# A change to a kernel

A Trainium2 kernel in raw Bass. Each change is traced through the code before it is run; then its result is given, and at the end why.

## The inputs

From the reference program:

~~~python
kernel_name = 'mk_adaln_d1_jaxref_r4_e501ff'
_drawn_inputs = setup_inputs
def setup_inputs(seed: int=0):
    np.random.seed(seed)
    _w = jnp.asarray
    def _L0_attn_setup():
        import jax, jax.numpy as jnp
        import numpy as np
        N_HEAD = 16
        key = jax.random.key(seed)
        k1, k2, k3 = jax.random.split(key, 3)
        B, T, C = (4, 512, 512)
        x = jax.random.normal(k1, (B, T, C), dtype=jnp.float32)
        W_attn = jax.random.normal(k2, (3 * C, C), dtype=jnp.float32) * 0.02
        W_proj = jax.random.normal(k3, (C, C), dtype=jnp.float32) * 0.02
        return {'x': x, 'W_attn': W_attn, 'W_proj': W_proj}
    _L0_attn_in = _L0_attn_setup()
    def _L0_ffn_setup():
        import jax, jax.numpy as jnp
        import numpy as np
        B, P = (32, 64)
        DIMS = [512, 1024, 1024, 512]
        key = jax.random.key(seed)
        ks = jax.random.split(key, 7)
        def lin(k, fan_out, fan_in):
            s = 1.0 / np.sqrt(fan_in)
            return jax.random.uniform(k, (fan_out, fan_in), jnp.float32, -s, s)
        return {'classifier_input': jax.random.normal(ks[0], (B, P, DIMS[0]), jnp.float32), 'W1': lin(ks[1], DIMS[1], DIMS[0]), 'b1': jax.random.uniform(ks[2], (DIMS[1],), jnp.float32, -0.02, 0.02), 'W2': lin(ks[3], DIMS[2], DIMS[1]), 'b2': jax.random.uniform(ks[4], (DIMS[2],), jnp.float32, -0.02, 0.02), 'W3': lin(ks[5], DIMS[3], DIMS[2]), 'b3': jax.random.uniform(ks[6], (DIMS[3],), jnp.float32, -0.02, 0.02)}
    _L0_ffn_in = _L0_ffn_setup()
    _L0_c = _w((lambda *s: np.random.randn(*s).astype(np.float32) * 0.05)(8, 512))
    _L0_wmod = _w((lambda *s: np.random.randn(*s).astype(np.float32) * 0.05)(512, 6 * 512) * 512 ** (-0.5))
    _d = {'L0_attn_x': _L0_attn_in['x'], 'L0_attn_W_attn': _L0_attn_in['W_attn'], 'L0_attn_W_proj': _L0_attn_in['W_proj'], 'L0_ffn_W1': _L0_ffn_in['W1'], 'L0_ffn_b1': _L0_ffn_in['b1'], 'L0_ffn_W2': _L0_ffn_in['W2'], 'L0_ffn_b2': _L0_ffn_in['b2'], 'L0_ffn_W3': _L0_ffn_in['W3'], 'L0_ffn_b3': _L0_ffn_in['b3'], 'L0_c': _L0_c, 'L0_wmod': _L0_wmod}
    _x0 = _d['L0_attn_x']
    _d['L0_attn_x'] = jax.random.normal(jax.random.fold_in(jax.random.key(seed), 1), (8, 512, 512), dtype=_x0.dtype)
    del _x0
    return _d
def setup_inputs(seed=0):
    import zlib
    import numpy as np
    out = dict(_drawn_inputs(seed))
    spreads = {}
    factors = {'L0_attn_W_attn': 8.0,
     'L0_attn_W_proj': 8.0,
     'L0_ffn_W1': 10.56,
     'L0_ffn_b1': 64.0,
     'L0_ffn_b2': 64.0,
     'L0_ffn_b3': 63.723,
     'L0_ffn_W2': 2.973}
    for name, (base, spread) in spreads.items():
        noise = np.random.default_rng([zlib.crc32(name.encode()), seed]).standard_normal(out[name].shape)
        drawn = base * np.exp(spread * noise) if base else spread * noise
        out[name] = jnp.asarray(drawn.astype(out[name].dtype))
    for name, factor in factors.items():
        out[name] = (out[name] * factor).astype(out[name].dtype)
    return out
~~~

## The kernel

This version passes the check below. Parts that the changes do not touch are left out, as marked.

~~~python
from contextlib import ExitStack
import concourse.bass as bass
from concourse import mybir
F32 = mybir.dt.float32
F32R = mybir.dt.float32r
F16 = mybir.dt.float16
BF16 = mybir.dt.bfloat16
ALU = mybir.AluOpType
ACT = mybir.ActivationFunctionType
AX = mybir.AxisListType
P = 128
B, T, C = 8, 512, 512
H, D = 16, 32
F = 1024
NC_ = C // P
NF = F // P
NT = T // P
PAIRS = H // 2
GROUPS = H // 4
UNITS = 5
# ... lines 21 to 24 left out
GATE_FLOOR = 0.25
VW = 3 * D + 1
TERMS = ((0, 0), (0, 1), (1, 0))
def f32(ap):
    return ap.bitcast(F32)
def wait_apart(engine, sem, value, held):
    engine.wait_ge(*held)
    engine.wait_ge(sem, value)
class Memory:
# ... lines 34 to 39 left out
    def sem(self, name):
        return self.ctx.enter_context(self.nc.semaphore(name))
def build(nc, x, wqkv_t, wproj_t, w1_t, b1_c, w2_t, b2_c, w3_t, b3, c_t, wmod, attn_dram, gate_dram, y_dram,
          y2_dram, x2_dram, out):
    with ExitStack() as ctx:
        mem = Memory(nc, ctx)
        ident = mem.sb("ident", [P, P])
# ... lines 47 to 53 left out
SHIFT, SCALE, GATE = range(3)
MOD_LOADS = [(3 * s + j, j) for s in range(2) for j in (SHIFT, SCALE)] + [(3 * s + GATE, s) for s in range(2)]
W_BLOCK = 2 * P
W_ORDER = [0, C, 2 * C, W_BLOCK, C + W_BLOCK, 2 * C + W_BLOCK]
BY_QUERY = ((0, 0, 3, 0), (1, 0, 2, 0), (1, 0, 0, 384), (2, 1, 3, 0), (3, 1, 2, 0), (3, 1, 0, 384),
            (4, 0, 1, 0), (4, 1, 1, 256))
BY_KEY = ((0, 0, 0, 0), (1, 0, 3, 0), (1, 0, 1, 128), (2, 1, 0, 0), (3, 1, 3, 0), (3, 1, 1, 128),
# ... lines 61 to 63 left out
def diagonals(bank, u, by_key):
    first = {t: col if by_key else col + P * t for u2, _, t, col in (BY_KEY if by_key else BY_QUERY) if u2 == u}
    if u in (0, 2):
        at = list(first.values())[0]
        return bank[:, at:at + P]
    if u == 4:
        at = 0 if by_key else P
        return bank[:].rearrange("p (h n) -> p h n", h=2)[:, :, at:at + P]
    at = min(first.values())
# ... lines 73 to 75 left out
TURN, QK, V = "turn", "qk", "v"
def qk(f):
    return [(QK, f, c) for c in range(NC_)]
# ... lines 79 to 81 left out
SEQUENCE = [(TURN, c) for c in range(NC_)] + qk(0) + qk(1) + qk(2) + qk(3) + values(0, 0) + values(0, 1) \
# ... lines 83 to 89 left out
SLOT_ORDER = [(NEXT_FROM + i) % PAIRS for i in range(PAIRS)]
WORK = {p: [[] for _ in range(UNITS)] for p in SLOT_ORDER}
# ... lines 92 to 96 left out
def last_item(item):
    return item[0] == TURN or item[-1] == (NC_ - 1 if item[0] == QK else 1)
def unit_of(item):
    return item if item[0] == TURN else item[:-1]
ORDER = [unit_of(i) for i in SEQUENCE if last_item(i)]
LIN = len(ORDER)
assert LIN % 2 == 0
def attention(nc, mem, x, wqkv_t, c_t, wmod, ident, mod_cols, attn_dram, gate_dram):
# ... lines 105 to 109 left out
    silu = mem.sb("silu", [P, NC_, B])
# ... lines 111 to 116 left out
    mod_now = mem.sb("mod_now", [P, 2 * NC_])
    full = mem.sb("full", [P, 2, T])
    h = mem.sb("h_parts", [P, 2, NC_, T], F32R)
    qk_parts = mem.sb("qk_parts", [P, 2, 2, 2, T], F32R)
    stack = [mem.sb(f"stack{g}", [P, 2, 4, T], F32R) for g in range(GROUPS // 2)]
    with ExitStack() as raw_ctx:
        raw = Memory(nc, raw_ctx).sb("wqkv_raw", [P, NC_, 3 * C])
    stack += [mem.sb(f"stack{g}", [P, 2, 4, T], F32R) for g in range(GROUPS // 2, GROUPS)]
# ... lines 125 to 127 left out
    with ExitStack() as gate_ctx:
        gmem = Memory(nc, gate_ctx)
        sign = gmem.sb("gate_sign", [B, 2, C])
        gates = gmem.sb("gates", [B, 2, C])
    prob = mem.sb("prob", [P, UNITS, 512])
    with ExitStack() as wm_ctx:
        wm = Memory(nc, wm_ctx).sb("wmod_sb", [P, 2, NC_, C])
# ... lines 135 to 138 left out
    o = mem.sb("o_rows", [P, 2, NT, P])
    score_bank, key_bank, lin_bank = mem.banks("score", 2), mem.banks("key_score", 2), mem.banks("lin", 2)
    o_bank, turn_bank = mem.banks("o_bank", 1)[0], mem.banks("turn", 1)[0]
# ... lines 142 to 155 stand in the diff
    key_done, prob_ready, lo_dve, lo_pool, pv_done, o_taken, o_scaled, consts, ones_ready = (
        mem.sem(n) for n in ("key_done", "prob_ready", "lo_dve", "lo_pool", "pv_done", "o_taken", "o_scaled",
                             "consts", "ones_ready"))
    o_out = [mem.sem(f"o_out{g}") for g in range(2)]
# ... lines 160 to 166 stand in the diff
    def w_block(tile, k):
        return tile[:, :, W_ORDER[k]:W_ORDER[k] + W_BLOCK]
    def w_ready(f):
        at = (f % 2) * C + f // 2 * P
        return 1 + max(k for k, first in enumerate(W_ORDER) if first <= at < first + W_BLOCK)
    def load_mod(engine, i):
        column, half = MOD_LOADS[i]
        engine.dma_start(wm[:, half], wmod.rearrange("(c p) n -> p c n", p=P)[:, :, column * C:(column + 1) * C])\
# ... lines 175 to 180 stand in the diff
        place = ORDER.index((V, g, t))
        return max([NT * o[1] + o[2] + 1 for i, o in enumerate(ORDER[:place]) if o[0] == V and (place - i) % 2 == 0],
                   default=0)
    def unit_no(b, p, u):
        return PAIRS * UNITS * b + UNITS * p + u
    def behind(b, p, lag, first):
        if p < lag:
            return None if first else (b - 1, p - lag + PAIRS)
        return (b, p - lag) if p - lag < PAIRS else None
    def work(b, p, u, more):
# ... lines 191 to 195 left out
        return late + [(b + 1 if p >= NEXT_FROM else b, item) for item in WORK[p][u]]
    def before_first():
        return [item for p in range(NEXT_FROM, PAIRS) for step in WORK[p] for item in step]
# ... lines 199 to 207 left out
    with nc.Block() as block:
        @block.sync
        def _(sp):
            def load_x(n):
                for t in range(NT):
# ... lines 213 to 224 stand in the diff
            for g in range(2):
                sp.sem_inc(o_out[g], 16)
            load_x(0)
# ... lines 228 to 246 stand in the diff
                        after_item(n, item)
                    done = behind(b, p, 4, first)
                    if u == 1 and done and done[1] % 2:
# ... lines 250 to 255 left out
            for g in range(2):
                sp.wait_ge(o_out[g], 16 + 16 * B * GROUPS // 2)
            sp.wait_ge(gates_out, 16)
        @block.gpsimd
        def _(pool):
            nc.gpsimd.memset(minus_half[:], -0.5).then_inc(consts, 1)
            nc.gpsimd.memset(ident[:], 0.0).then_inc(pool_step, 1)
            nc.gpsimd.memset(ident_bf[:], 0.0).then_inc(pool_step, 1)
            nc.gpsimd.memset(mask_qk[:], 0.0).then_inc(pool_step, 1)
            nc.gpsimd.memset(mask_kq[:], 0.0).then_inc(pool_step, 1)
            pool.wait_ge(consts, 1)
            pool.wait_ge(pool_step, 4)
            for m in (ident, ident_bf):
                nc.gpsimd.affine_select(out=m[:], in_=m[:], compare_op=ALU.not_equal, fill=1.0, base=0,
                                        pattern=[[-1, P]], channel_multiplier=1).then_inc(pool_step, 1)
            nc.gpsimd.affine_select(out=mask_qk[:], in_=mask_qk[:], compare_op=ALU.is_ge, fill=MASKED, base=0,
                                    pattern=[[-1, P]], channel_multiplier=1).then_inc(pool_step, 1)
            nc.gpsimd.affine_select(out=mask_kq[:], in_=mask_kq[:], compare_op=ALU.is_ge, fill=MASKED, base=0,
                                    pattern=[[1, P]], channel_multiplier=-1).then_inc(pool_step, 1)
            pool.sem_inc(lo_pool, len(LO_ON_POOL))
            pool.sem_inc(o_scaled, SCALED_CREDITS)
            def ones(g):
                pool.wait_ge(ones_ready, g + 1)
                nc.gpsimd.memset(f32(stack[g][3 * D:3 * D + 2, 1, :, :]), 1.0).then_inc(ones_ready, 1)
# ... lines 280 to 282 left out
            nc.gpsimd.memset(v[:, :, :, 3 * D:VW], 1.0).then_inc(ones_ready, 1)
            ones(0)
            pool.wait_ge(ones_ready, 2)
            inverse_deviation(0)
            def low_part(n, item):
# ... lines 288 to 294 stand in the diff
                g, t = item[1:3]
                hs = slice(g * H // 2, (g + 1) * H // 2)
                rest = full[:, ORDER.index((V, g, t)) % 2, 0:C // 2].rearrange("p (h d) -> p h d", d=D)
                pool.wait_ge(v_mid_ready, v_no(n, g, t) + 1)
                nc.gpsimd.tensor_tensor(v[:, t, hs, 0:D], rest, v[:, t, hs, 2 * D:3 * D], ALU.subtract)\
                    .then_inc(v_split, 1)
            for item in before_first():
                low_part(0, item)
# ... lines 303 to 313 stand in the diff
                        pool.wait_ge(prob_ready, KEY_CREDITS + unit_no(*key, u) + 1)
                        nc.gpsimd.tensor_tensor(prob_lo[:, key[1] % 2, u, :], prob[:, u, :],
                                                prob_hi[:, key[1] % 2, u, :], ALU.subtract).then_inc(lo_pool, 1)
                    done = behind(b, p, 4, first)
                    if u == 0 and done:
# ... lines 319 to 321 left out
                        if q % 2 == 0:
                            pool.wait_ge(o_out[g % 2], 16 + 16 * (GROUPS // 2 * n + g // 2))
                        nc.gpsimd.tensor_tensor(
                            o[:, g % 2, :, q % 2 * 2 * D:(q % 2 + 1) * 2 * D].rearrange("p t (h d) -> p t h d", h=2),
                            o_sum[:, q % 2], o_rcp[:, q % 2].to_broadcast([P, NT, 2, D]), ALU.mult)\
# ... lines 327 to 332 left out
        @block.scalar
        def _(act):
            act.dma_start(cc[:], c_t.rearrange("(c p) b -> p c b", p=P)).then_inc(c_in, 16)
            for i in range(2):
                load_mod(act, i)
            act.sem_inc(prob_ready, KEY_CREDITS)
            act.sem_inc(turn_taken, 1)
            act.sem_inc(max_in[PAIRS - 1], 32)
            def modulate(n, c):
                if c == 0:
# ... lines 343 to 351 stand in the diff
                nc.scalar.copy(qk_parts[:, f // 2 % 2, f % 2, 0, :], lin_bank_of((QK, f))[:]).then_inc(lin_act, 1)
            def v_high_parts(n, g, t):
                def heads(ap):
                    return ap.rearrange("p (h d) -> p h d", d=D)
                hs = slice(g * H // 2, (g + 1) * H // 2)
                nc.scalar.copy(v[:, t, hs, D:2 * D], heads(lin_bank_of((V, g, t))[:, 0:C // 2])).then_inc(lin_act, 1)
                act.wait_ge(lin_taken, LIN_CREDITS + lin_no(n, (V, g, t)) + 1)
                nc.scalar.copy(v[:, t, hs, 2 * D:3 * D], heads(full[:, ORDER.index((V, g, t)) % 2, 0:C // 2]))\
                    .then_inc(v_mid_ready, 1)
            def after_item(n, item, very_first=False):
                if not last_item(item):
                    return
                unit = unit_of(item)
                if item[0] == QK and item[1] % 2 == 0 and not (very_first and item[1] < 4):
                    g = item[1] // 2
                    act.wait_ge(stack_in[(g - 2) % GROUPS], 16 * STACK_DMAS * (n + 1 if g >= 2 else n))
                act.wait_ge(lin_done, lin_no(n, unit) + 1)
                if item[0] == TURN:
                    modulate(n, item[1])
                elif item[0] == QK:
                    qk_hi(item[1])
                else:
                    v_high_parts(n, item[1], item[2])
            def weights_high(k):
                act.wait_ge(raw_in[k], 16)
# ... lines 377 to 393 stand in the diff
                        bank = key_bank[(UNITS * q + u) % 2]
                        act.wait_ge(key_done, unit_no(n, q, u) + 1)
                        if u == 0:
                            act.wait_ge(pv_done, PV_CREDITS + H * n + 2 * (q - 2) + 2)
                        nc.scalar.activation(prob_hi[:, q % 2, u, :], bank[:], ACT.Exp, scale=SOFTMAX_SCALE,
                                             bias=P_SHIFT)
                        if u in LO_ON_DVE:
                            act.wait_ge(lo_dve, len(LO_ON_DVE) * (PAIRS * n + q) + LO_ON_DVE.index(u) + 1)
                        else:
                            act.wait_ge(lo_pool, len(LO_ON_POOL) * (PAIRS * n + q) + LO_ON_POOL.index(u) + 1)
                        nc.scalar.activation(prob[:, u, :], bank[:], ACT.Exp, scale=SOFTMAX_SCALE, bias=P_SHIFT)\
                            .then_inc(prob_ready, 1)
                    turned = behind(b, p, 1, first)
# ... lines 407 to 416 left out
        def _(dve):
            dve.sem_inc(lin_taken, LIN_CREDITS)
            dve.sem_inc(v_split, V_CREDITS)
            dve.sem_inc(score_taken, SCORE_CREDITS)
            dve.sem_inc(lo_dve, len(LO_ON_DVE))
            dve.sem_inc(o_taken, O_CREDITS)
# ... lines 423 to 432 left out
            def take_mod(n):
                nc.vector.tensor_copy(mod_now[:], mod_cols[:, 0, :, n]).then_inc(mod_ready, 1)
            def normalise(n, tiles):
                dve.wait_ge(rstd_ready, n + 1)
                for t in tiles:
# ... lines 438 to 444 stand in the diff
                                        f32(qk_parts[:, f // 2 % 2, f % 2, 0, :]), ALU.subtract).then_inc(lin_taken, 1)
            def heads(ap):
                return ap.rearrange("p (h d) -> p h d", d=D)
            def v_rest(n, g, t):
                hs = slice(g * H // 2, (g + 1) * H // 2)
                before = v_before(g, t)
                if before:
                    dve.wait_ge(v_split, V_CREDITS + V_UNITS * n + before)
                rest = heads(full[:, ORDER.index((V, g, t)) % 2, 0:C // 2])
                nc.vector.tensor_tensor(rest, heads(lin_bank_of((V, g, t))[:, 0:C // 2]), v[:, t, hs, D:2 * D],
                                        ALU.subtract).then_inc(lin_taken, 1)
            def after_item(n, item):
                if not last_item(item):
                    return
                if item[0] == TURN:
                    dve.wait_ge(lin_act, lin_no(n, item) + 1)
                    h_high(n, item[1])
                    return
                dve.wait_ge(lin_act, lin_no(n, unit_of(item)) + 1)
                if item[0] == QK:
                    qk_lo(item[1])
                else:
                    v_rest(n, item[1], item[2])
            def weights_low(k):
                dve.wait_ge(w_hi, k + 1)
# ... lines 470 to 493 stand in the diff
            nc.vector.reciprocal(silu[:], silu[:]).then_inc(silu_step, 1)
            dve.wait_ge(silu_step, 2)
            nc.vector.tensor_tensor(silu[:], silu[:], cc[:], ALU.mult).then_inc(silu_step, 1)
# ... lines 497 to 513 stand in the diff
                    dve.wait_ge(o_scaled, PAIRS * n + q + 1)
                parts = o_bank[:, 0:NT * VW].rearrange("p (t w) -> p t w", t=NT)
                nc.vector.tensor_reduce(o_sum[:, q % 2, :, hh, :],
                                        parts[:, :, 0:3 * D].rearrange("p t (k d) -> p t d k", k=3),
                                        axis=AX.X, op=ALU.add)
# ... lines 519 to 526 stand in the diff
                        dve.wait_ge(turn_done, PAIRS * n + q + 1)
                        dve.wait_ge(max_in[(q - 1) % PAIRS], 32 * (n + 1 if q else n))
                        nc.vector.tensor_scalar_mul(max_rows[:, 0, :], turn_bank[0:2 * NT, 0:P], -1.0)\
                            .then_inc(max_hi, 1)
                        dve.wait_ge(max_hi, PAIRS * n + q + 1)
                        nc.vector.scalar_tensor_tensor(
                            out=max_rows[:, 1, :], in0=turn_bank[0:2 * NT, 0:P], scalar=-1.0,
                            in1=f32(max_rows[:, 0, :]), op0=ALU.mult, op1=ALU.subtract).then_inc(turn_taken, 1)
                    weighted = behind(b, p, 3, first)
                    if weighted and u in (2, 4):
                        gather_output(*weighted, u // 2 - 1)
                    if p < PAIRS:
                        bank = score_bank[(UNITS * p + u) % 2]
                        dve.wait_ge(score_done, unit_no(b, p, u) + 1)
                        if u == 4:
                            last = nc.vector.reduce_max(row_max[:, p % 2, :, 1],
                                                        bank[:].rearrange("p (h k) -> p h k", h=2), AX.X)
# ... lines 544 to 548 left out
                    key = behind(b, p, 2, first)
                    if key and u in LO_ON_DVE:
                        dve.wait_ge(prob_ready, KEY_CREDITS + unit_no(*key, u) + 1)
                        nc.vector.tensor_tensor(prob_lo[:, key[1] % 2, u, :], prob[:, u, :],
                                                prob_hi[:, key[1] % 2, u, :], ALU.subtract).then_inc(lo_dve, 1)
                    for n, item in work(b, p, u, more):
                        after_item(n, item)
                    if more and (p, u) in STATS_AT:
                        row_stats(b + 1, (STATS_AT.index((p, u)),))
# ... lines 558 to 560 left out
                    if more and (p, u) in NORM_AT:
                        normalise(b + 1, (NORM_AT.index((p, u)),))
            over_batches(dve, slot)
        @block.tensor
        def _(pe):
# ... lines 566 to 572 stand in the diff
            def qk_terms(n, f, c):
                if f == 0:
                    pe.wait_ge(h_low, NC_ * n + c + 1)
                if isinstance(n, int) and n == 0 and c == 0:
                    pe.wait_ge(w_lo, w_ready(f))
                at = (f % 2) * C + (f // 2) * P
                for k, (wl, hl) in enumerate(TERMS):
                    mm = nc.tensor.matmul(lin_bank_of((QK, f))[:], wqkv[:, wl, c, at:at + P], h[:, hl, c, :],
                                          start=(c == 0 and k == 0), stop=(c == NC_ - 1 and k == 2))
                return mm
            def v_terms(n, g, t, i):
                at = 2 * C + g * C // 2
                if isinstance(n, int) and n == 0 and i == 0:
                    pe.wait_ge(w_lo, 1 + W_ORDER.index(at))
                for c in (2 * i, 2 * i + 1):
                    for k, (wl, hl) in enumerate(TERMS):
                        mm = nc.tensor.matmul(lin_bank_of((V, g, t))[:, 0:C // 2], h[:, hl, c, t * P:(t + 1) * P],
                                              wqkv[:, wl, c, at:at + C // 2],
# ... lines 591 to 598 stand in the diff
                elif item[0] == QK:
                    mm = qk_terms(n, item[1], item[2])
                else:
# ... lines 602 to 631 stand in the diff
                    pe.wait_ge(score_taken, unit_no(b, p, u) + 1)
                    nc.tensor.matmul(diagonals(bank, u, False), ident_bf[:], mask_for(mask_qk, u),
                                     start=True, stop=False, skip_group_check=True)
                if key:
                    bank = key_bank[(UNITS * key[1] + u) % 2]
                    pe.wait_ge(prob_ready, unit_no(*key, u) + 1)
                    nc.tensor.matmul(diagonals(bank, u, True), ident_bf[:], mask_for(mask_kq, u),
                                     start=True, stop=False, skip_group_check=True)
            def scores_by_query(b, p, u):
# ... lines 641 to 646 stand in the diff
                    mm = nc.tensor.matmul(bank[:, col:col + n], rows[:, 0, t * P:(t + 1) * P], rows[:, 1, 0:n],
                                          start=False, stop=True,
                                          skip_group_check=True)
                mm.then_inc(score_done, 1)
            def scores_by_key(b, p, u):
                bank = key_bank[(UNITS * p + u) % 2]
                if u == 0:
                    pe.wait_ge(max_in[p], (64 if p == PAIRS - 1 else 32) + 32 * b)
                for _, hh, t, col in (r for r in BY_KEY if r[0] == u):
                    head, n = 2 * p + hh, T - P * t
                    rows = stack[head // 4][0:3 * D + 2, :, head % 4, :]
                    mm = nc.tensor.matmul(bank[:, col:col + n], rows[:, 1, t * P:(t + 1) * P], rows[:, 0, t * P:T],
                                          start=False, stop=True,
                                          skip_group_check=True)
                mm.then_inc(key_done, 1)
            def weighted_values(b, p, hh):
                head = 2 * p + hh
                if hh == 0:
                    pe.wait_ge(lo_dve, len(LO_ON_DVE) * (PAIRS * b + p + 2))
                    pe.wait_ge(lo_pool, len(LO_ON_POOL) * (PAIRS * b + p + 2))
                    if p % (PAIRS // 2) == 0:
                        pe.wait_ge(v_split, V_CREDITS + V_UNITS * b + NT * (p // (PAIRS // 2) + 1))
                pe.wait_ge(o_taken, O_CREDITS + H * b + head)
                place = {t: (u, col) for u, h2, t, col in BY_KEY if h2 == hh}
                for i in range(NT):
                    for j in range(i + 1):
                        u, col = place[j]
                        at = col + P * (i - j)
                        for part, low in ((prob_hi, 0), (prob_lo, D)):
                            mm = nc.tensor.matmul(o_bank[:, i * VW + low:(i + 1) * VW], part[:, p % 2, u, at:at + P],
                                                  v[:, j, head, low:VW], start=(j == 0 and part is prob_hi),
                                                  stop=(j == i and part is prob_lo))
# ... lines 679 to 691 stand in the diff
                        scores_by_query(b, p, u)
                    if key:
                        scores_by_key(*key, u)
                    turned = behind(b, p, 1, first)
                    if u == 1 and turned:
# ... lines 697 to 699 left out
                        nc.tensor.transpose(turn_bank[0:2 * NT, 0:P],
                                            row_max[:, q % 2].rearrange("p h t -> p (h t)"), ident[:])\
# ... lines 702 to 704 left out
                    weighted = behind(b, p, 3, first)
# ... lines 706 to 708 left out
HB = T // 2
# ... lines 710 to 715 left out
BLOCKS = ((0, 0), (0, 1), (1, 0), (1, 1))
# ... lines 717 to 742 left out
TURNED, PROJ, ROWS = "turned", "proj", "rows"
# ... lines 744 to 752 left out
AUX_NO = {item: i for i, item in enumerate(AUX)}
# ... lines 754 to 761 left out
def mlp(nc, mem, x, attn_dram, gate_dram, y_dram, y2_dram, x2_dram, wproj_t, w1_t, w2_t, w3_t, b1_c, b2_c, b3, ident, mod_cols,
# ... lines 763 to 775 left out
    made = (c11, u2, u3, p1)
# ... lines 777 to 788 left out
    with ExitStack() as expand_ctx:
# ... lines 790 to 794 left out
        at = emem.sb("attn_tiles", [P, NT, C])
# ... lines 796 to 820 left out
    const_in, gb_in = mem.sem("const_in"), mem.sem("gb_in")
    at_in, proj_in = mem.sem("at_in"), mem.sem("proj_in")
    w1_in = [mem.sem(f"w1_in{i}") for i in range(4)]
    w2_in = [mem.sem(f"w2_in{i}") for i in range(5)]
    w3_in = [mem.sem(f"w3_in{i}") for i in range(4)]
    ga_in = [mem.sem(f"ga_in{i}") for i in range(2)]
    x_in = [mem.sem(f"res_in{i}") for i in range(2)]
    x2_out = [mem.sem(f"x2_out{i}") for i in range(2)]
    blk_in = [mem.sem(f"blk_in{i}") for i in range(4)]
    y_out = [mem.sem(f"y_out{i}") for i in range(4)]
    y2_out = [mem.sem(f"y2_out{i}") for i in range(STEPS)]
    late_in = [mem.sem(f"late_in{i}") for i in range(STEPS)]
    xs_in, xs_out = mem.sem("xs_in"), mem.sem("xs_out")
    x2_in = [mem.sem(f"x2_in{i}") for i in range(2)]
    gate_in = [mem.sem(f"gate_in{i}") for i in range(2)]
    out_done = [mem.sem(f"out_done{i}") for i in range(2)]
    (w_sum, w_hi, w_ready, att_hi, att_lo, proj_taken, x2_ready, aggr_done, var_ready, rstd_ready, x_norm, rows_act,
     gb_b3_ready, xs_ready, minus_mean, aux_done, op_hi, op_ready, op_sum, prod_done, p1_done, post_done, relu_done, g_done,
     add_done, y_sum, consts) = (mem.sem(n) for n in (
# ... lines 840 to 851 left out
    def block(n, i):
        if layer(n) > EXPAND:
            return blk[i][:]
        rows, cols = BLOCKS[i]
# ... lines 856 to 882 left out
    with nc.Block() as whole:
        @whole.sync
        def _(sp):
            def load_at(k):
                if k:
                    sp.wait_ge(aux_done, AUX_NO[(TURNED, k - 1, 3)] + 1)
                sp.dma_start(at[:], rows_of(attn_dram, k)).then_inc(at_in, 16)
# ... lines 890 to 928 left out
            def store_sum(n, s):
                sp.wait_ge(y_sum, 4 * (n - B) + SUM_OPS.index(s) + 1)
                src = {2: s3, 4: u2, 1: s2, 6: s4}[s]
# ... lines 932 to 1103 left out
        def _(act):
# ... lines 1105 to 1154 left out
            def relu(n, i):
                bias = (b1_cols, b2_cols)[layer(n)]
                for m in range(4):
                    here = made[i][:, m // 2, m % 2 * HB:m % 2 * HB + HB]
                    src = here
                    if i == C11:
# ... lines 1161 to 1167 left out
                        src = acc["a"][m // 2][:, m % 2 * HB:m % 2 * HB + HB]
# ... lines 1169 to 1185 left out
            def w2_hi(s):
                for half in range(2):
                    c = slice(2 * half, 2 * half + 2)
                    src = w2_whole[s][:, 1, c]
                    if s == 4:
                        act.wait_ge(prod_done, done_no(B - 1, 1, 1) + 1)
                        src = w2_whole[2][:, 0, c]
# ... lines 1193 to 1196 left out
                    elif s == 6:
                        act.wait_ge(prod_done, done_no(B - 1, 5, 1) + 1)
                        src = w2_whole[5][:, 0, c]
# ... lines 1200 to 1301 left out
        def _(dve):
# ... lines 1303 to 1306 left out
            def gate_rows(k, t):
                dve.wait_ge(aux_done, proj_aux(k, t))
                if t == 0:
                    dve.wait_ge(ga_in[k % 2], 16 * (k // 2 + 1))
                if NT * k + t >= 2:
                    dve.wait_ge(x2_ready, NT * k + t - 1)
                nc.vector.tensor_tensor(gated[:, t % 2], aux_bank[AUX_NO[(PROJ, k, t)] % 2][:], ga[:, k % 2], ALU.mult)\
                    .then_inc(proj_taken, 1)
# ... lines 1315 to 1515 left out
            def gate(n, i):
                k = n - CONTRACT * B
                cols = HB * BLOCKS[i][1]
                rows = gb[:, k % 2, cols:cols + HB].unsqueeze(1).broadcast_to([P, 2, HB])
                dst = part(made[i], n, 0).rearrange("p (m n) -> p m n", n=HB)
                src = dst
                if i == C11:
# ... lines 1523 to 1525 left out
                    src = bank_of(n, 3, 0)[:].rearrange("p (m n) -> p m n", n=HB)
# ... lines 1527 to 1529 left out
            def add_gated(n, i):
# ... lines 1531 to 1533 left out
                rows, cols = BLOCKS[i]
# ... lines 1535 to 1558 left out
            def expand(n):
                k = n
                rows, turn, last = k + 1 < B, k + 2 < B, k == B - 1
# ... lines 1562 to 1703 left out
        def _(pe):
# ... lines 1705 to 1711 left out
            def turn_attention(k, c):
                bank = aux_bank[AUX_NO[(TURNED, k, c)] % 2]
# ... lines 1714 to 1716 left out
                for t in range(NT):
                    mm = nc.tensor.transpose(bank[:, t * P:(t + 1) * P], at[:, t, c * P:(c + 1) * P], ident[:])
                mm.then_inc(aux_done, 1)
            def project(k, t):
                bank = aux_bank[AUX_NO[(PROJ, k, t)] % 2]
# ... lines 1722 to 1726 left out
                for c in range(NC_):
                    for i, (wl, dl) in enumerate(TERMS):
                        mm = nc.tensor.matmul(bank[:], turned[:, dl, c, t * P:(t + 1) * P], wproj[:, wl, c, :],
                                              start=(c == 0 and i == 0), stop=(c == NC_ - 1 and i == 2))
                mm.then_inc(aux_done, 1)
            def turn_rows(k, c):
                bank = aux_bank[AUX_NO[(ROWS, k, c)] % 2]
# ... lines 1734 to 1736 left out
                for t in range(NT):
                    mm = nc.tensor.transpose(bank[:, t * P:(t + 1) * P], xn[:, t, c * P:(c + 1) * P], ident[:])
# ... lines 1739 to 1762 left out
            def product(n, s):
# ... lines 1764 to 1768 left out
                for m in range(M_TILES[where]):
# ... lines 1770 to 1773 left out
                    for c in range(tiles):
                        for i, (wl, dl) in enumerate(TERMS):
# ... lines 1776 to 1778 left out
                            if where == CONTRACT:
                                mm = nc.tensor.matmul(dst, data[:, dl, c, cols], w3[s][:, wl, c, :],
# ... lines 1781 to 1820 left out
~~~

## The check

Each version is built for the chip and then run in the instruction-level simulator with its race detector on. The run must end, and the outputs must be finite and agree with the reference within bounds. A version can fail by a data race, a semaphore race, a deadlock, NaN or inf, wrong values, a read of memory that it has not written, or a refusal by the build. The simulator fills memory that was never written with NaN and refuses most reads of bytes that still belong to an earlier tile.

## Change 1, to the kernel above

~~~diff
--- before.py
+++ after.py
@@ -142,14 +142,16 @@
     c_in, gates_out = mem.sem("c_in"), mem.sem("gates_out")
     raw_in = [mem.sem(f"raw_in{k}") for k in range(len(W_ORDER))]
     wm_in = [mem.sem(f"wm_in{j}") for j in range(2)]
-    pool_step, exp_done, silu_step, mod_mm, mod_taken, gate_step, w_hi, w_lo = (
-        mem.sem(n) for n in ("pool_step", "exp_done", "silu_step", "mod_mm", "mod_taken", "gate_step", "w_hi", "w_lo"))
+    pool_step, exp_done, silu_step, mod_mm, mod_row, mod_turned, mod_taken, gate_row, gate_step, w_hi, w_lo = (
+        mem.sem(n) for n in ("pool_step", "exp_done", "silu_step", "mod_mm", "mod_row", "mod_turned", "mod_taken",
+                             "gate_row", "gate_step", "w_hi", "w_lo"))
     x_in = [mem.sem(f"x_in{t}") for t in range(NT)]
     aggr_done, var_ready, rstd_ready, x_norm, mod_ready = (
         mem.sem(n) for n in ("aggr_done", "var_ready", "rstd_ready", "x_norm", "mod_ready"))
     lin_done, lin_act, lin_taken, h_low = (mem.sem(n) for n in ("lin_done", "lin_act", "lin_taken", "h_low"))
     v_mid_ready, v_split = (mem.sem(n) for n in ("v_mid_ready", "v_split"))
     stack_in = [mem.sem(f"stack_in{g}") for g in range(GROUPS)]
+    first_stack_in = [mem.sem(f"first_stack_in{j}") for j in range(4)]
     score_done, score_taken, max_hi, turn_done, turn_taken = (
         mem.sem(n) for n in ("score_done", "score_taken", "max_hi", "turn_done", "turn_taken"))
     max_in = [mem.sem(f"max_in{p}") for p in range(PAIRS)]
@@ -160,7 +162,7 @@
     LIN_CREDITS, SCORE_CREDITS, KEY_CREDITS, PV_CREDITS, SCALED_CREDITS, V_CREDITS = 2, 2, 2, 4, 2, 2
     O_CREDITS = 1
     STACK_DMAS = 3 * 4
-    MOD_STEPS, GATE_STEPS = 2, 10
+    MOD_STEPS, GATE_STEPS = 2, 8
     V_UNITS = 2 * NT
     def lin_no(n, unit):
         return LIN * n + ORDER.index(unit)
@@ -175,6 +177,10 @@
             .then_inc(wm_in[half], 16)
     def lin_bank_of(unit):
         return lin_bank[ORDER.index(unit) % 2]
+    def turn_bank_of(n, c):
+        return score_bank[c - 2] if n == 0 and c >= 2 else lin_bank_of((TURN, c))
+    def full_of(n, c):
+        return o[:, c - 2].rearrange("p t n -> p (t n)") if n == 0 and c >= 2 else full[:, c % 2, :]
     def v_no(n, g, t):
         return V_UNITS * n + NT * g + t
     def v_before(g, t):
@@ -213,12 +219,21 @@
                     sp.dma_start(xt[:, t, :], x[n, t * P:(t + 1) * P, :]).then_inc(x_in[t], 16)
             def load_stack(n, g):
                 sp.wait_ge(lin_taken, LIN_CREDITS + lin_no(n, (QK, 2 * g + 1)) + 1)
-                for block_row, (q_part, k_part) in enumerate(((0, 0), (1, 0), (0, 1))):
+                if n == 0 and g == 0:
                     for j in range(4):
-                        src = f32(qk_parts[32 * j:32 * j + 32, g % 2, :, :, :]).rearrange("p s l n -> p (s l) n")
-                        step = 2 + k_part - q_part
-                        sp.dma_start(f32(stack[g][32 * block_row:32 * block_row + 32, :, j, :]),
-                                     src[:, q_part:q_part + step + 1:step, :]).then_inc(stack_in[g], 16)
+                        for block_row in range(3):
+                            load_rows(g, block_row, j, first_stack_in[j])
+                    sp.sem_inc(stack_in[0], 16 * STACK_DMAS)
+                    return
+                for block_row in range(3):
+                    for j in range(4):
+                        load_rows(g, block_row, j, stack_in[g])
+            def load_rows(g, block_row, j, arrived):
+                q_part, k_part = ((0, 0), (1, 0), (0, 1))[block_row]
+                src = f32(qk_parts[32 * j:32 * j + 32, g % 2, :, :, :]).rearrange("p s l n -> p (s l) n")
+                step = 2 + k_part - q_part
+                sp.dma_start(f32(stack[g][32 * block_row:32 * block_row + 32, :, j, :]),
+                             src[:, q_part:q_part + step + 1:step, :]).then_inc(arrived, 16)
             def after_item(n, item):
                 if item[0] == QK and item[1] % 2 and last_item(item):
                     load_stack(n, item[1] // 2)
@@ -228,19 +243,17 @@
             for k, first in enumerate(W_ORDER):
                 sp.dma_start(w_block(raw, k), wqkv_t.rearrange("(c p) n -> p c n", p=P)[:, :, first:first + W_BLOCK])\
                     .then_inc(raw_in[k], 16)
-            for step in (1, 2):
-                sp.wait_ge(mod_mm, step)
-                for half in range(2):
-                    load_mod(sp, 2 * step + half)
-                for item in before_first():
-                    if item[0] == QK and item[1] // 2 == step - 1:
-                        after_item(0, item)
+            for half in range(2):
+                sp.wait_ge(mod_mm, half + 1)
+                load_mod(sp, 2 + half)
+            for item in before_first():
+                after_item(0, item)
             def slot(b, p, first, more):
                 if p == 0 and more:
                     wait_apart(sp, lin_done, lin_no(b, (TURN, NC_ - 1)) + 1, (o_out[0], 16))
                     load_x(b + 1)
                 for u in range(UNITS):
-                    if first and (p, u) == (1, 3):
+                    if first and (p, u) == (2, 0):
                         sp.wait_ge(gate_step, GATE_STEPS)
                         sp.dma_start(gate_dram.rearrange("b (g n) -> b g n", g=2), gates[:]).then_inc(gates_out, 16)
                     for n, item in work(b, p, u, more):
@@ -288,7 +301,7 @@
                 if item[0] == TURN:
                     c = item[1]
                     pool.wait_ge(lin_taken, LIN_CREDITS + lin_no(n, item) + 1)
-                    nc.gpsimd.tensor_tensor(h[:, 1, c, :], full[:, c % 2, :], f32(h[:, 0, c, :]), ALU.subtract)\
+                    nc.gpsimd.tensor_tensor(h[:, 1, c, :], full_of(n, c), f32(h[:, 0, c, :]), ALU.subtract)\
                         .then_inc(h_low, 1)
                 if item[0] != V or not last_item(item):
                     return
@@ -303,11 +316,30 @@
             pool.wait_ge(h_low, NC_)
             pool.wait_ge(v_split, V_CREDITS + sum(item[0] == V and last_item(item) for item in before_first()))
             ones(1)
-            pool.wait_ge(w_lo, len(W_ORDER))
-            for g in range(GROUPS // 2, GROUPS):
-                ones(g)
-            pool.wait_ge(ones_ready, 1 + GROUPS)
+            pool.wait_ge(ones_ready, 3)
+            def make_gate(g):
+                made = 4 * g
+                pool.wait_ge(gate_row, g + 1)
+                if g == 0:
+                    pool.wait_ge(mod_turned, 2)
+                nc.gpsimd.tensor_scalar(sign[:, g], gates[:, g], 0.0, 0.5, ALU.is_ge, ALU.subtract)\
+                    .then_inc(gate_step, 1)
+                pool.wait_ge(gate_step, made + 1)
+                nc.gpsimd.tensor_tensor(gates[:, g], gates[:, g], sign[:, g], ALU.mult).then_inc(gate_step, 1)
+                pool.wait_ge(gate_step, made + 2)
+                nc.gpsimd.tensor_scalar(gates[:, g], gates[:, g], GATE_FLOOR / 2, 4.0, ALU.max, ALU.mult)\
+                    .then_inc(gate_step, 1)
+                pool.wait_ge(gate_step, made + 3)
+                nc.gpsimd.tensor_tensor(gates[:, g], gates[:, g], sign[:, g], ALU.mult).then_inc(gate_step, 1)
             def slot(b, p, first, more):
+                if first and p == 2:
+                    for g in range(2):
+                        make_gate(g)
+                if first and p == 3:
+                    pool.wait_ge(w_lo, len(W_ORDER))
+                    for g in range(GROUPS // 2, GROUPS):
+                        ones(g)
+                    pool.wait_ge(ones_ready, 1 + GROUPS)
                 for u in range(UNITS):
                     key = behind(b, p, 2, first)
                     if key and u in LO_ON_POOL:
@@ -343,9 +375,9 @@
                     act.wait_ge(mod_ready, n + 1)
                 if c < 2:
                     act.wait_ge(v_split, V_CREDITS - 1 + c + V_UNITS * n)
-                if c >= 2:
+                elif n:
                     act.wait_ge(h_low, NC_ * n + c - 1)
-                nc.scalar.activation(full[:, c % 2, :], lin_bank_of((TURN, c))[:], ACT.Identity,
+                nc.scalar.activation(full_of(n, c), turn_bank_of(n, c)[:], ACT.Identity,
                                      scale=mod_now[:, NC_ + c:NC_ + c + 1], bias=mod_now[:, c:c + 1])\
                     .then_inc(lin_act, 1)
             def qk_hi(f):
@@ -377,17 +409,34 @@
                 nc.scalar.copy(w_block(wqkv[:, 0], k), w_block(raw, k)).then_inc(w_hi, 1)
             act.wait_ge(c_in, 16)
             nc.scalar.activation(silu[:], cc[:], ACT.Exp, scale=-1.0).then_inc(exp_done, 1)
-            for k in range(3):
-                weights_high(k)
+            def take_rows(s):
+                for j in range(2):
+                    act.wait_ge(mod_mm, 2 * s + j + 1)
+                    nc.scalar.copy((gates, sign)[s][:, j], key_bank[j][0:B, :]).then_inc(mod_row, 1)
+            def take_gate(g):
+                act.wait_ge(mod_mm, 4 + g + 1)
+                if g == 0:
+                    act.wait_ge(mod_turned, 1)
+                nc.scalar.copy(gates[:, g], key_bank[g][0:B, :]).then_inc(gate_row, 1)
+            take_rows(0)
+            weights_high(0)
             for item in before_first():
                 after_item(0, item, very_first=True)
+                if item == (TURN, 1):
+                    weights_high(1)
                 if item == (TURN, NC_ - 1):
-                    for k in range(3, len(W_ORDER)):
+                    for k in range(2, len(W_ORDER)):
                         weights_high(k)
             def slot(b, p, first, more):
                 if first and p == 2:
                     act.wait_ge(gates_out, 16)
                 for u in range(UNITS):
+                    if first and (p, u) == (0, 2):
+                        take_rows(1)
+                        for half in range(2):
+                            load_mod(act, 4 + half)
+                    if first and p == 1 and u in (1, 3):
+                        take_gate(u // 2)
                     key = behind(b, p, 2, first)
                     if key:
                         n, q = key
@@ -438,7 +487,7 @@
                     nc.vector.tensor_scalar(xt[:, t, :], xt[:, t, :], mean_var[:, t, 0:1], rstd[:, t:t + 1],
                                             ALU.subtract, ALU.mult).then_inc(x_norm, 1)
             def h_high(n, c):
-                nc.vector.tensor_scalar(h[:, 0, c, :], lin_bank_of((TURN, c))[:], mod_now[:, NC_ + c:NC_ + c + 1],
+                nc.vector.tensor_scalar(h[:, 0, c, :], turn_bank_of(n, c)[:], mod_now[:, NC_ + c:NC_ + c + 1],
                                         mod_now[:, c:c + 1], ALU.mult, ALU.add).then_inc(lin_taken, 1)
             def qk_lo(f):
                 nc.vector.tensor_tensor(qk_parts[:, f // 2 % 2, f % 2, 1, :], lin_bank_of((QK, f))[:],
@@ -470,24 +519,11 @@
                 nc.vector.tensor_tensor(w_block(wqkv[:, 1], k), w_block(raw, k), f32(w_block(wqkv[:, 0], k)),
                                         ALU.subtract).then_inc(w_lo, 1)
             def take_columns(s):
-                dve.wait_ge(mod_mm, s + 1)
+                dve.wait_ge(mod_turned, s + 1)
                 made = o_bank[:, s * 2 * NC_ * B:(s + 1) * 2 * NC_ * B].rearrange("p (j b) -> p j b", b=B)
                 nc.vector.tensor_copy(mod_cols[:, s, 0:NC_, :], made[:, 0:NC_]).then_inc(mod_taken, 1)
                 nc.vector.tensor_scalar_add(mod_cols[:, s, NC_:2 * NC_, :], made[:, NC_:2 * NC_], 1.0)\
                     .then_inc(mod_taken, 1)
-            def take_gate(g):
-                rows = key_bank[g][0:B, :]
-                dve.wait_ge(mod_mm, 3 + g)
-                nc.vector.tensor_scalar(sign[:, g], rows, 0.0, 0.5, ALU.is_ge, ALU.subtract).then_inc(gate_step, 1)
-                nc.vector.tensor_copy(gates[:, g], rows).then_inc(gate_step, 1)
-                dve.wait_ge(gate_step, 5 * g + 2)
-                nc.vector.scalar_tensor_tensor(out=gates[:, g], in0=gates[:, g], scalar=-1.0, in1=gates[:, g],
-                                               op0=ALU.mult, op1=ALU.max).then_inc(gate_step, 1)
-                dve.wait_ge(gate_step, 5 * g + 3)
-                nc.vector.tensor_scalar(gates[:, g], gates[:, g], GATE_FLOOR, 2.0, ALU.max, ALU.mult)\
-                    .then_inc(gate_step, 1)
-                dve.wait_ge(gate_step, 5 * g + 4)
-                nc.vector.tensor_tensor(gates[:, g], gates[:, g], sign[:, g], ALU.mult).then_inc(gate_step, 1)
             dve.wait_ge(exp_done, 1)
             nc.vector.tensor_scalar_add(silu[:], silu[:], 1.0).then_inc(silu_step, 1)
             dve.wait_ge(silu_step, 1)
@@ -497,17 +533,17 @@
             row_stats(0, range(NT))
             variance(0)
             normalise(0, range(NT))
-            for k in range(3):
-                weights_low(k)
             take_columns(0)
             dve.wait_ge(mod_taken, 2)
             take_mod(0)
+            weights_low(0)
             for item in before_first():
                 after_item(0, item)
+                if item == (TURN, 1):
+                    weights_low(1)
                 if item == (TURN, NC_ - 1):
-                    for k in range(3, len(W_ORDER)):
+                    for k in range(2, len(W_ORDER)):
                         weights_low(k)
-            take_columns(1)
             def gather_output(n, q, hh):
                 dve.wait_ge(pv_done, PV_CREDITS + H * n + 2 * q + hh + 1)
                 if hh == 0:
@@ -519,8 +555,8 @@
                 nc.vector.reciprocal(o_rcp[:, q % 2, :, hh, :], parts[:, :, 3 * D:VW]).then_inc(o_taken, 1)
             def slot(b, p, first, more):
                 for u in range(UNITS):
-                    if first and p == 1 and u in (0, 2):
-                        take_gate(u // 2)
+                    if first and (p, u) == (1, 0):
+                        take_columns(1)
                     turned = behind(b, p, 1, first)
                     if u == 2 and turned:
                         n, q = turned
@@ -566,7 +602,7 @@
             def turn(n, c):
                 if c == 0:
                     pe.wait_ge(x_norm, NT * (n + 1))
-                bank = lin_bank_of((TURN, c))
+                bank = turn_bank_of(n, c)
                 for t in range(NT):
                     mm = nc.tensor.transpose(bank[:, t * P:(t + 1) * P], xt[:, t, c * P:(c + 1) * P], ident[:])
                 return mm
@@ -591,8 +627,9 @@
                                               start=(c == 0 and k == 0), stop=(c == NC_ - 1 and k == 2))
                 return mm
             def do_item(n, item):
-                if item[0] == TURN or item[-1] == 0:
-                    place = ORDER.index(unit_of(item))
+                if n == 0 and item in (qk(0)[0], qk(1)[0]):
+                    pe.wait_ge(lin_taken, LIN_CREDITS + item[1] + 1)
+                elif (item[0] == TURN or item[-1] == 0) and not (n == 0 and item[0] == TURN):
                     pe.wait_ge(lin_taken, lin_no(n, unit_of(item)) + 1)
                 if item[0] == TURN:
                     mm = turn(n, item[1])
@@ -602,30 +639,40 @@
                     mm = v_terms(n, *item[1:])
                 if last_item(item):
                     mm.then_inc(lin_done, 1)
-            def mod_columns(s):
+            def mod_rows(s):
                 for j in (SHIFT, SCALE):
                     pe.wait_ge(wm_in[j], 16 * (s + 1))
+                    if s:
+                        pe.wait_ge(mod_row, 2 * (s - 1) + j + 1)
+                    for c in range(NC_):
+                        mm = nc.tensor.matmul(key_bank[j][0:B, :], silu[:, c, :], wm[:, j, c, :],
+                                              start=(c == 0), stop=(c == NC_ - 1))
+                    mm.then_inc(mod_mm, 1)
+            def mod_columns(s):
+                rows = (gates, sign)[s]
+                for j in (SHIFT, SCALE):
+                    pe.wait_ge(mod_row, 2 * s + j + 1)
                     for block in range(NC_):
                         at = ((s * 2 + j) * NC_ + block) * B
-                        for c in range(NC_):
-                            mm = nc.tensor.matmul(o_bank[:, at:at + B], wm[:, j, c, block * P:(block + 1) * P],
-                                                  silu[:, c, :], start=(c == 0), stop=(c == NC_ - 1))
-                mm.then_inc(mod_mm, 1)
+                        mm = nc.tensor.transpose(o_bank[:, at:at + B], rows[:, j, block * P:(block + 1) * P],
+                                                 ident[0:B, 0:B])
+                mm.then_inc(mod_turned, 1)
             def gate_rows(g):
                 pe.wait_ge(wm_in[g], 16 * 3)
+                pe.wait_ge(mod_row, 2 + g + 1)
                 for c in range(NC_):
                     mm = nc.tensor.matmul(key_bank[g][0:B, :], silu[:, c, :], wm[:, g, c, :],
                                           start=(c == 0), stop=(c == NC_ - 1))
                 mm.then_inc(mod_mm, 1)
             pe.sem_inc(pv_done, PV_CREDITS)
+            pe.wait_ge(pool_step, 8)
             pe.wait_ge(silu_step, 3)
+            mod_rows(0)
             mod_columns(0)
-            pe.wait_ge(pool_step, 8)
-            for item in before_first():
+            first_items = before_first()
+            first_items[NC_:3 * NC_] = [item for pair in zip(qk(0), qk(1)) for item in pair]
+            for item in first_items:
                 do_item(0, item)
-                if item == (QK, 1, NC_ - 1):
-                    pe.wait_ge(mod_taken, MOD_STEPS)
-                    mod_columns(1)
             def masks(b, p, u, key):
                 if p < PAIRS:
                     bank = score_bank[(UNITS * p + u) % 2]
@@ -641,6 +688,8 @@
                 bank = score_bank[(UNITS * p + u) % 2]
                 if u == 0:
                     pe.wait_ge(stack_in[p // 2], 16 * STACK_DMAS * (b + 1))
+                if b == 0 and p < 2 and u in (0, 2):
+                    pe.wait_ge(first_stack_in[2 * p + u // 2], 16 * 3)
                 for _, hh, t, col in (r for r in BY_QUERY if r[0] == u):
                     head, n = 2 * p + hh, P * (t + 1)
                     rows = stack[head // 4][0:3 * D, :, head % 4, :]
@@ -679,13 +728,19 @@
                 mm.then_inc(pv_done, 1)
             def slot(b, p, first, more):
                 if first and p == 2:
-                    pe.wait_ge(gate_step, GATE_STEPS)
-                    pe.wait_ge(ones_ready, 1 + GROUPS)
+                    pe.wait_ge(gate_row, 2)
+                    pe.wait_ge(ones_ready, 3)
                 if first and p == 3:
                     pe.wait_ge(mod_taken, 2 * MOD_STEPS)
+                if first and p == 6:
+                    pe.wait_ge(ones_ready, 1 + GROUPS)
                 for u in range(UNITS):
-                    if first and p == 0 and u in (2, 4):
-                        gate_rows(u // 2 - 1)
+                    if first and (p, u) == (0, 1):
+                        mod_rows(1)
+                    if first and (p, u) == (0, 4):
+                        mod_columns(1)
+                    if first and p == 1 and u in (0, 2):
+                        gate_rows(u // 2)
                     key = behind(b, p, 2, first)
                     masks(b, p, u, key)
                     if p < PAIRS:
~~~

### Trace

1. Hunks in order.
- Semaphores: adds mod_row, mod_turned, gate_row and first_stack_in[0..3]; GATE_STEPS goes from 10 to 8.
- turn_bank_of and full_of: in batch 0, chunks 2 and 3 use score_bank[0..1] and o[:, 0..1].
- SP: group 0 of batch 0 loads head by head on first_stack_in[j], with a sequencer increment of stack_in[0]. The wmod reloads and the gates store move.
- Pool: the low part reads full_of; make_gate is new; ones(2) and ones(3) move to slot 3.
- ACT: modulate, take_rows, take_gate, weight order, last wmod loads.
- DVE: turn_bank_of, take_columns waits on mod_turned, take_gate removed.
- PE: wait rules in do_item, mod_rows, transposing mod_columns, interleaved qk(0)/qk(1), first_stack_in waits, moved gate and ones waits.

2. Are the modulation rows ordered? mod_rows(0) gives mod_mm 1 and 2. ACT copies key_bank[j][0:8] to gates[:, j], giving mod_row 1 and 2. mod_columns(0) waits for those values, and `pe.wait_ge(pool_step, 8)` covers ident. The transpose takes [8,128] with an [8,8] identity to [128,8]. Block columns are (s*2+j)*32+8*block, at most 120 to 127, inside o_bank. DVE reads after mod_turned 1. The layout matches the old one.

3. Is wm overwritten while it is read? SP reloads half 0 after mod_mm 1 and half 1 after mod_mm 2, when those matmuls are complete. mod_rows(1) waits for wm_in 32 and mod_row 1 and 2, and gives mod_mm 3 and 4. ACT waits for both before `load_mod(act, 4 + half)`. gate_rows(g) waits for wm_in 48 and mod_row 3+g, so the key banks have been copied out. Its counts are mod_mm 5 and 6, as take_gate asks.

4. mod_columns(1) lost its mod_taken wait. Can it meet take_columns(0) in o_bank? DVE waits for mod_taken 2 before its first lin_taken, and PE has waited on later lin_taken values before slot (0,4). Ordered. take_columns(1) waits for mod_turned 2, and PE waits for mod_taken 4 before weighted values start at p = 3.

5. Gate rows. ACT overwrites gates after mod_turned 1. Pool overwrites sign after mod_turned 2 and gate_row g+1. All Pool operands are in SBUF. The steps are sign = ±0.5, g*sign = |g|/2, max(0.125) times 4 = 2*max(|g|, 0.25), then times sign: the former result. Eight increments match GATE_STEPS. SP waits for 8, the store raises gates_out, and ACT still waits for that at p = 2. PE waits for gate_row 2 before key masks. No wait cycle appears: PE (0,1), ACT (0,2), PE (0,4), DVE (1,0), PE (1,0) and (1,2), ACT (1,1) and (1,3), Pool p = 2, SP (2,0).

6. Turn banks. TURN 0 to 3 use lin 0, lin 1, score 0, score 1, so no initial wait is needed. (QK,0) has ORDER index 4, bank 0, and waits for lin_taken 3; (QK,1), bank 1, waits for 4. Those are chunks 0 and 1 taken. DVE waits for lin_act before h_high, so ACT and DVE do not read one bank together. The first mask on score_bank passes on credits, but qk(0) at c = 3 waited for `h_low` 4, which follows every read of the score banks. The o scratch is read by Pool, which makes the later `o_scaled` writes to o only behind its own wait for `h_low` 4, which covers those reads. Its placement relative to wm depends on lines 135 to 138, which are left out.

7. Interleaved qk(0)/qk(1): f = 0 waits for h_low c+1 before f = 1 uses the same c. w_ready gives 1 and 2; blocks 0 and 1 are made before chunk 2 is taken. The accumulations use separate banks, and lin_done still counts 5 then 6.

8. ones_ready: v gives 1, ones(0) 2, ones(1) 3, ones(2) and ones(3) 4 and 5. Group 2 is first read with the ones row by key pair 4 in slot 6, where PE waits for 5. load_stack(0, 2) over raw follows lin_taken of (QK,5), after all weights_low.

9. Do the query scores wait for their rows? Each first_stack_in[j] gets 3*16 = 48. BY_QUERY uses hh = 0 for u = 0 and 1, and hh = 1 for u = 2 and 3; unit 4 follows both. PE waits on index 2p + u//2: 0 and 1 at p = 0, 2 and 3 at p = 1. The written stack rows are covered.

10. Who else used stack_in[0]? ACT does: for even f, outside the first f < 4, `act.wait_ge(stack_in[(g - 2) % GROUPS], 16 * STACK_DMAS * (n + 1 if g >= 2 else n))`. At n = 0, f = 4, g = 2, this is stack_in[0] >= 192. It guards `qk_parts[:, f // 2 % 2, ...]`, index 0, which qk_hi(4) overwrites and the group-0 DMAs read as source.

11. Formerly the 192 was twelve completed DMAs. Now `sp.sem_inc(stack_in[0], 16 * STACK_DMAS)` runs on SP right after twelve DMAs are issued, and they increment only first_stack_in. The Trainium skill's DMA page says data has landed only at the DMA's own full completion count, and completion is not FIFO per issuing engine. So ACT's wait no longer proves that the reads of qk_parts ended. DVE's qk_lo(4) follows ACT and inherits the hole.

12. Is it closed another way? ACT also waits for lin_done of (QK,4), which PE raises. PE has seen j = 0 and 1 after (0,2), j = 2 after (1,0) and j = 3 only after (1,2). If (QK,4) ends on PE before (1,2), PE's first_stack_in waits do not order the DMA reads of partitions 96 to 127, or 64 to 127 if in pair 0 from (0,2) on, before qk_hi(4)'s write. If it ends later, PE's waits close it.

13. Where does (QK,4) fall? The lines that fill WORK, the rest of SEQUENCE and NEXT_FROM are left out. The printed counts: 4 + 32 + 16 = 52 items over 40 unit places, about 1.3 each. Pool counts V items in before_first, so pre-work probably includes TURN, qk(0..3) and some values, 22 items or more. Stack group 2 must be ready by p = 4, so qk(4) and qk(5) come early. An even spread puts the end of qk(4) in pair 0 or early in pair 1. This is an estimate, not a proof.

14. Can `n == 0` misfire? The passing code writes `isinstance(n, int) and n == 0`, so n may be a runtime value in the loop. How such a value compares is not printed; nothing is concluded.

15. Weighing: the modulation, gate, turn-bank and ones paths close, and no deadlock was found. The one broken guard is stack_in[0] for reuse of qk_parts index 0, where an issue-time increment replaces completion. The forecast is a data race between a group-0 stack DMA reading qk_parts and ACT's qk_hi(4), conditional on the unprinted placement. If qk(4) ends after PE's (1,2) wait, that wait closes it and the version would pass.

Verdict before the run: it fails with a data race (chance of passing: 49 in 100).

### Result

The version failed with a data race.

~~~text
RaceCondition: Single-core race (core 0)
WRITE(qk_parts) without proper synchronization with prior op READ(qk_parts) that updates first_stack_in3 to 16, but this WRITE only waited on first_stack_in3 >= 0. The prior op is SDMA packets on HWDGE queue of SP (qSPDynamicHW) engines 0,1,2,3,4,5,6,7,8,9,10,11,12,13,14,15 (#21 on engine 0).
Prior Instruction I-78 :  SP DMACopy out=[dt.float32@stack0_set+1536:[[4096, 32], [2048, 2], [1, 512]]] in=[dt.float32@qk_parts_set+393216:[[4096, 32], [1024, 2], [1, 512]]] queue=qSPDynamicHW mode=Copy oob_is_err=True cce_op=AluOpType.bypass single_packet=False ant_dge_precooked=False  update:S[first_stack_in3]+=16
Current Instruction I-1628 : ACT TensorCopy wait:S[lin_done]>=12 out=[dt.float32r@qk_parts_set:[[4096, 128], [1, 512]]] in=[dt.float32@lin1_set:[[512, 128], [1, 512]]]  update:S[lin_act]++1
~~~

## Trying a fix

Steps 10 to 12 found this fault. I-78 is a group-0 load reading qk_parts partitions 96 to 127 and raising first_stack_in3. I-1628, waiting lin_done>=12, is qk_hi(4) writing that source. ACT can wait for all four first_stack_in counts at 48; stack_in[0] only shows issue.

~~~diff
--- before.py
+++ after.py
@@ -398,4 +398,7 @@
                     g = item[1] // 2
                     act.wait_ge(stack_in[(g - 2) % GROUPS], 16 * STACK_DMAS * (n + 1 if g >= 2 else n))
+                    if isinstance(n, int) and n == 0 and g == 2:
+                        for arrived in first_stack_in:
+                            act.wait_ge(arrived, 16 * 3)
                 act.wait_ge(lin_done, lin_no(n, unit) + 1)
                 if item[0] == TURN:
~~~

ACT now waits for all twelve group-0 loads before qk_hi(4); DVE follows through lin_act, so both qk_parts writes are ordered. Each count is 3 times 16, its final value, so no later increment disturbs it. SP issues these loads before its slots, with no dependence on (QK,4), so no wait cycle appears. PE keeps its head-by-head waits. The remaining risk is a later race among the moved gates or reused buffers that this stop hid. Chance of passing: 80 in 100.

The patched version failed with a data race.

~~~text
RaceCondition: Serialization hazard (Pool instruction with Q7 core 6 writing SBUF partitions 96-111 then Pool instruction with Q7 core 0 writing SBUF partitions 96-111): the earlier instruction is Pool instruction #39 and engine Pool is only synchronized with Pool instructions through #34 when the current instruction issues; two Q7 cores both reading, or both writing, the same 16 SBUF partitions at the same time can corrupt data and hang the Pool engine (seen on trn2 hardware). Make the Pool engine wait for the earlier instruction's completion before it issues the current one.
Earlier instruction:
I-704 :  PL TensorTensor wait:S[prob_ready]>=7 out=[dt.float16@prob_lo_set+2048:[[5120, 128], [1, 512]]] in=[dt.float32@prob_set+2048:[[2560, 128], [1, 512]], dt.float16@prob_hi_set+2048:[[5120, 128], [1, 512]]] op=AluOpType.subtract  update:S[lo_pool]++1
Current instruction:
[cut]
~~~

### A second try, on top of the first

The first fault is gone; another, which it hid, now shows. I-704 waits for prob_ready>=7, KEY_CREDITS 2 plus unit 4 plus 1: the low part of key pair 0, made in slot (2,4) on 128 partitions, so core 6 holds 96 to 111. The current instruction is cut; likely it is ones(2), the memset from 3 * D = 96 that change 1 moved to slot 3, where core 0 holds those partitions. Its waits, w_lo and ones_ready, never cover lo_pool. A repair can put I-704's completion before ones(2), or ones(2) before I-704. Before the slots, h_low and v_split already settle Pool's 128-partition work ahead of ones(1), and w_lo 6 guards raw. Returning ones(2) and ones(3) there needs no count over left-out work. make_gate starts at partition 0, without this slip.

~~~diff
--- before.py
+++ after.py
@@ -317,5 +317,8 @@
             pool.wait_ge(v_split, V_CREDITS + sum(item[0] == V and last_item(item) for item in before_first()))
             ones(1)
-            pool.wait_ge(ones_ready, 3)
+            pool.wait_ge(w_lo, len(W_ORDER))
+            for g in range(GROUPS // 2, GROUPS):
+                ones(g)
+            pool.wait_ge(ones_ready, 1 + GROUPS)
             def make_gate(g):
                 made = 4 * g
@@ -336,9 +339,4 @@
                     for g in range(2):
                         make_gate(g)
-                if first and p == 3:
-                    pool.wait_ge(w_lo, len(W_ORDER))
-                    for g in range(GROUPS // 2, GROUPS):
-                        ones(g)
-                    pool.wait_ge(ones_ready, 1 + GROUPS)
                 for u in range(UNITS):
                     key = behind(b, p, 2, first)
~~~

All four ones now finish before Pool enters its slots, and the ones_ready wait for 5 separates core 0 there from every later 128-partition instruction. DVE issues all six weights_low after TURN 3, independently of Pool's slots, so no wait cycle appears. PE's waits for 3 and 5 still hold, since ones(2) itself waits for 3. The remaining risk is another fault further on, in reused buffers or the later batches. Chance of passing: 82 in 100.

The patched version passed the check.

The run confirms both patches together; the `ones` hunk was not tested without the wait, and the patched version was not run on a chip. The patch cures both faults and gives up deferring `ones(2)` and `ones(3)`. They might stay in slot 3 behind waits for every earlier Pool instruction on 128 partitions, by `lo_pool` and any `v_split` or `h_low` due; those counts rest on left-out lines, and this was not run. "all six weights_low after TURN 3" is false: `weights_low(0)` precedes the items, `weights_low(1)` follows (TURN, 1).

## Why change 1 failed

The rule for the first fault is the Trainium skill's, on its DMA page: a DMA's full completion increment shows that it is done, and its issue does not. Before the change the twelve loads themselves raised `stack_in[0]`, so ACT's wait for 192 stood for the end of their reads. A chip has the same hole: a late DMA could carry group 2's values into `stack0`. Whether one is that late is not run.

The second fault has another rule. The Trainium skill's GPSIMD page says that a Q7 core starts its share of the next Pool instruction while other cores may still be busy with the one before. In a compute instruction the cores are counted from the operand's start partition, so a memset that starts at 96 gives those partitions to another core than a 128-partition instruction does. The message as printed does not name the memset, but the `ones` memsets are the only printed Pool instructions that start at 96, and the last patch moves only two of them and their waits. Pool must wait for the earlier instruction's completion; program order is not enough. Before the change, these memsets stood ahead of the slots, behind the `h_low` and `v_split` waits.

The trace in hindsight. The forecast was right about the first failure. Step 10 found the second user of `stack_in[0]`, and steps 11 and 12 decided the case. Step 13 rested on left-out lines for the place of (QK,4). The result settles it: `lin_done` 12 means ORDER index 11, and no wait on `first_stack_in3` ordered the write.

Step 15 is false where it says that the ones paths close and that one guard is broken. Step 8 counted `ones_ready` and the readers of the ones rows, but did not ask which Pool instructions may still run on those partitions when the memsets start in slot 3. Step 15's last sentence is false too: had qk(4) ended after PE's (1,2) wait, the Pool fault would still have failed the version. Step 6 left open where the `o` scratch lies and step 14 how `n` compares in the loop; the failure messages speak to neither, though the patched version keeps both constructs.

To carry over. When completions are moved from one semaphore to others and the old one is raised by hand, list every wait on the old semaphore, those that guard reuse of the DMA's source included. A sequencer increment after the issue of a DMA, with nothing between that waits for the DMA's completion, proves nothing about its end. When a Pool instruction is moved among others that start at a different partition, check that Pool has waited for every earlier Pool instruction that gives the same partitions to another core, and that every later such instruction comes after a wait for the moved one.
